# A change to a kernel

A Trainium2 kernel in raw Bass for eight cores. Each change is traced through the code before it is run; then its result is given, and at the end why.

## The inputs

From the reference program:

~~~python
kernel_name = 'mk_recurrent_d1_jaxref_2048_9c1908'
def setup_inputs(seed: int = 0):
    np.random.seed(seed)
    _w = jnp.asarray
    def _L0_attn_setup():
        import jax, jax.numpy as jnp
        import numpy as np
        B, T, FEATS, HEAD = (2, 2048, 2048, 16)
        DIM_HEAD = FEATS // HEAD
        EPS = float(jnp.finfo(jnp.float32).eps)
        def _rms_norm(u, g):
            return u * jax.lax.rsqrt(jnp.mean(u * u, axis=-1, keepdims=True) + EPS) * g
        key = jax.random.key(seed)
        kx, kw = jax.random.split(key)
        x = jax.random.normal(kx, (B, T, FEATS), dtype=jnp.float32)
        W = jax.random.normal(kw, (FEATS, FEATS), dtype=jnp.float32) / np.sqrt(FEATS)
        g1 = jnp.ones((DIM_HEAD,), dtype=jnp.float32)
        g2 = jnp.ones((DIM_HEAD,), dtype=jnp.float32)
        g3 = jnp.ones((DIM_HEAD,), dtype=jnp.float32)
        return {'x': x, 'W': W, 'g1': g1, 'g2': g2, 'g3': g3}
    _L0_attn_in = _L0_attn_setup()
    def _L0_ffn_setup():
        import jax, jax.numpy as jnp
        import numpy as np
        HIDDEN = 2048
        INTER = 8192
        B, S = (4, 1024)
        def _qmatmul(x, w_int8, scale):
            y = jnp.einsum('bsh,ho->bso', x, w_int8.astype(x.dtype))
            return y * scale
        key = jax.random.key(seed)
        ks = jax.random.split(key, 7)
        x = jax.random.normal(ks[0], (B, S, HIDDEN), dtype=jnp.float32)
        w_gate = jax.random.randint(ks[1], (HIDDEN, INTER), -128, 128, dtype=jnp.int32).astype(jnp.int8)
        w_up = jax.random.randint(ks[2], (HIDDEN, INTER), -128, 128, dtype=jnp.int32).astype(jnp.int8)
        w_down = jax.random.randint(ks[3], (INTER, HIDDEN), -128, 128, dtype=jnp.int32).astype(jnp.int8)
        s_gate = jax.random.uniform(ks[4], (INTER,), dtype=jnp.float32) * 0.02 + 0.001
        s_up = jax.random.uniform(ks[5], (INTER,), dtype=jnp.float32) * 0.02 + 0.001
        s_down = jax.random.uniform(ks[6], (HIDDEN,), dtype=jnp.float32) * 0.02 + 0.001
        return {'x': x, 'w_gate': w_gate, 'w_up': w_up, 'w_down': w_down, 's_gate': s_gate, 's_up': s_up, 's_down': s_down}
    _L0_ffn_in = _L0_ffn_setup()
    _d = {
        "L0_attn_x": _L0_attn_in["x"],
        "L0_attn_W": _L0_attn_in["W"],
        "L0_attn_g1": _L0_attn_in["g1"],
        "L0_attn_g2": _L0_attn_in["g2"],
        "L0_attn_g3": _L0_attn_in["g3"],
        "L0_ffn_w_gate": _L0_ffn_in["w_gate"],
        "L0_ffn_w_up": _L0_ffn_in["w_up"],
        "L0_ffn_w_down": _L0_ffn_in["w_down"],
        "L0_ffn_s_gate": _L0_ffn_in["s_gate"],
        "L0_ffn_s_up": _L0_ffn_in["s_up"],
        "L0_ffn_s_down": _L0_ffn_in["s_down"],
    }
    _x0 = _d["L0_attn_x"]
    _d["L0_attn_x"] = jax.random.normal(jax.random.fold_in(jax.random.key(seed), 1), (4, 2048, 2048), dtype=_x0.dtype)
    del _x0
    return _d
~~~

## The kernel

This version passes the check below. Parts that the changes do not touch are left out, as marked.

~~~python
import numpy as np
import ml_dtypes
import concourse.bass as bass
import concourse.mybir as mybir
from concourse.bass_utils import run_bass_kernel_spmd
from contextlib import ExitStack
F32 = mybir.dt.float32
BF16 = mybir.dt.bfloat16
I8 = mybir.dt.int8
AF = mybir.ActivationFunctionType
AX = mybir.AxisListType
ALU = mybir.AluOpType
KB = 1024
NTB = 16
NH = 16
NT = 2048
NC = 2048
ITOT = 8192
SEMAPHORES = (
    "small_in", "consts_set", "gq_set",
# ... lines 21 to 32 stand in the diff
def build():
    nc = bass.Bass("TRN2", target_bir_lowering=False)
    x_in = nc.dram_tensor("x_in", [NT, NC], F32, kind="ExternalInput")
    wt_in = nc.dram_tensor("wt_in", [NC, NC], F32, kind="ExternalInput")
    ws_in = nc.dram_tensor("ws_in", [NC, NC], F32, kind="ExternalInput")
    g1_in = nc.dram_tensor("g1_in", [128, 1], F32, kind="ExternalInput")
    g2_in = nc.dram_tensor("g2_in", [128, 1], F32, kind="ExternalInput")
    g3_in = nc.dram_tensor("g3_in", [128, 1], F32, kind="ExternalInput")
    wgu_in = nc.dram_tensor("wgu_in", [64, 128, 2, 16, 128], I8, kind="ExternalInput")
    wd_in = nc.dram_tensor("wd_in", [64, 128, 4, 512], I8, kind="ExternalInput")
    sg_in = nc.dram_tensor("sg_in", [128, 64], F32, kind="ExternalInput")
    su_in = nc.dram_tensor("su_in", [128, 64], F32, kind="ExternalInput")
# ... lines 45 to 61 stand in the diff
    sd_bc = sb("sd_bc", [128, 2048], F32, 0)
    xr_t = [sb(f"xr_t{i}", [128, 512], F32, 8 * KB + i * 2 * KB) for i in range(4)]
    s_sb = [sb(f"s_sb{i}", [128, 512], BF16, 16 * KB + i * KB) for i in range(4)]
    dsc = [sb(f"dsc{i}", [128, 512], F32, 20 * KB + i * 2 * KB) for i in range(2)]
    dsl = [sb(f"dsl{i}", [128, 512], F32, 24 * KB + i * 2 * KB) for i in range(2)]
    outs_t = [sb(f"outs_t{i}", [128, 512], F32, 28 * KB + i * 2 * KB) for i in range(2)]
    x_t = [sb(f"x_t{i}", [128, 2048], F32, o)
# ... lines 69 to 116 stand in the diff
        sb_ld = [ctx.enter_context(nc.semaphore(f"sb_in{i}")) for i in range(4)]
        o_st = [ctx.enter_context(nc.semaphore(f"out_st{i}")) for i in range(2)]
        s_st = [sem["s_out0"], sem["s_out1"]]
        block = ctx.enter_context(nc.Block())
        def join(eng, own, n):
            eng.nop().then_inc(stage[own], 1)
# ... lines 123 to 134 stand in the diff
                    if 4 * tb + grp >= 2:
                        t.wait_ge(sem["xnT_set"], xnT_count(tb, grp) - 2)
                    bank = 4 + grp % 2
                    for kk in range(4):
                        k = grp * 4 + kk
                        mm = t.matmul(
                            PS[:, bank * 512 + kk * 128: bank * 512 + (kk + 1) * 128],
                            xn_t[tb % 2][:, 128 * k:128 * (k + 1)], ident[:, :],
                            start=True, stop=True)
                    mm.then_inc(sem["xn_turned"], 1)
            def project(tb):
                t.wait_ge(sem["xnT_set"], 4 * tb + 4)
                for fh in range(2):
                    if tb >= 1:
                        t.wait_ge(sem["rn_set"], 2 * (tb - 1) + fh + 1)
                    pofs = fh * 1024
                    for k in range(16):
                        if tb == 0 and fh == 0 and k % 2 == 0:
                            t.wait_ge(wt_ld[(k // 2) % 2], 16 * (k // 4 + 1))
                        lhsT = (xnT_lo[:, k, 128 * tb:128 * (tb + 1)] if tb < 8
                                else xnT_t[tb % 2][:, k, :])
                        for n in range(2):
                            mm = t.matmul(
                                PS[:, pofs + 512 * n: pofs + 512 * (n + 1)], lhsT,
                                whT[:, k, 1024 * fh + 512 * n: 1024 * fh + 512 * (n + 1)],
                                start=(k == 0), stop=(k == 15))
                    mm.then_inc(sem["w_done"], 1)
            for tb in range(NTB + 1):
                if tb >= 1:
                    project(tb - 1)
                if tb < NTB:
# ... lines 166 to 247 stand in the diff
                pofs = (tb % 2) * 2048
# ... lines 249 to 262 stand in the diff
            join(t, "pe", 3)
            for u in range(128):
                blk, half = divmod(u, 2)
                pg = (u % 4) * 1024
                w = wgu[blk % 4]
                if half == 0:
                    t.wait_ge(wgu_ld[blk % 4], 16 * (blk // 4 + 1))
                if u >= 4:
                    t.wait_ge(sem["fuse_set"], u - 3)
                for k in range(16):
                    t.matmul(PS[:, pg:pg + 512], w[:, 0, k, :],
                             xnT_lo[:, k, 512 * half:512 * (half + 1)],
                             start=(k == 0), stop=(k == 15))
                for k in range(16):
                    mm = t.matmul(PS[:, pg + 512:pg + 1024], w[:, 1, k, :],
                                  xnT_lo[:, k, 512 * half:512 * (half + 1)],
                                  start=(k == 0), stop=(k == 15))
                mm.then_inc(sem["gu_done"], 1)
            for grp in range(64):
                oc, q = divmod(grp, 16)
                t.wait_ge(wd_ld[grp % 8], 16 * (grp // 8 + 1))
                if grp == 15:
                    t.wait_ge(sem["fuse_set"], 128)
                for rt in range(8):
                    if q == 0 and oc == 0:
                        t.wait_ge(sem["fuse_set"], 125 + rt // 2)
                    elif q == 0:
                        t.wait_ge(sem["dn_scaled"], 8 * (oc - 1) + rt + 1)
                    for u in range(4):
                        mm = t.matmul(PS[:, 512 * rt:512 * (rt + 1)],
                                      fuse[:, 4 * q + u, 128 * rt:128 * (rt + 1)],
                                      wdb[grp % 8][:, u, :],
                                      start=(q == 0 and u == 0), stop=(q == 15 and u == 3))
                    if q == 15:
                        mm.then_inc(sem["dn_done"], 1)
                    elif rt == 7:
# ... lines 299 to 308 stand in the diff
                v.wait_ge(sem["ln_stat"], 3 * tb + 1)
                v.tensor_mul(lnst[:, 3:4], lnst[:, 2:3], lnst[:, 2:3]).then_inc(sem["ln_stat"], 1)
                v.wait_ge(sem["ln_stat"], 3 * tb + 2)
                v.tensor_scalar(lnst[:, 4:5], lnst[:, 0:1], 1.0 / 2048.0,
                                lnst[:, 3:4], ALU.mult, ALU.subtract).then_inc(sem["ln_stat"], 1)
                v.wait_ge(sem["ln_rstd"], 2 * tb + 2)
                v.tensor_scalar(lnst[:, 6:7], lnst[:, 2:3], lnst[:, 5:6],
                                -1.0, ALU.mult, ALU.mult).then_inc(sem["ln_nmr"], 1)
            def norm(tb):
                for fh in range(2):
                    i = 2 * tb + fh
                    v.wait_ge(sem["w_sq"], i + 1)
                    v.reduce_sum(
                        rmsS[:, 8 * fh:8 * (fh + 1)],
                        bass.AP(PS, 3072, [[4096, 128], [128, 8], [1, 128]]),
# ... lines 324 to 330 stand in the diff
            for tb in range(NTB + 1):
                if tb < NTB:
                    stats(tb)
                if tb >= 1:
# ... lines 335 to 387 stand in the diff
                v.wait_ge(sem["s_done"], tb + 1)
                if tb >= 2:
                    v.wait_ge(s_st[tb % 2], 16 * (tb // 2))
                v.tensor_copy(s_stage[tb % 2][:, :],
                              PS[:, (tb % 2) * 2048:(tb % 2) * 2048 + 2048]).then_inc(sem["s_staged"], 1)
            v.wait_ge(sem["s_staged"], 8)
            join(v, "dve", 3)
            for u in range(128):
                blk, half = divmod(u, 2)
                pu = (u % 4) * 1024 + 512
                v.wait_ge(sem["gu_done"], u + 1)
                v.wait_ge(sem["silu_set"], u + 1)
                v.scalar_tensor_tensor(
                    fuse[:, blk, 512 * half:512 * (half + 1)], PS[:, pu:pu + 512],
                    suv[:, blk:blk + 1], silu_t[u % 2][:, :],
                    ALU.mult, ALU.mult).then_inc(sem["fuse_set"], 1)
            v.wait_ge(sem["sd_in"], 16)
            def scale_bank(i):
                oc, rt = divmod(i, 8)
# ... lines 407 to 409 left out
                v.tensor_tensor(dsc[i % 2][:, :], PS[:, 512 * rt:512 * (rt + 1)],
                                sd_bc[:, 512 * oc:512 * (oc + 1)],
                                ALU.mult).then_inc(sem["dn_scaled"], 1)
            def gate_and_add(i):
                v.wait_ge(sem["dn_silu"], i + 1)
                v.wait_ge(sb_ld[i % 4], 16 * (i // 4 + 1))
                v.tensor_tensor(dsc[i % 2][:, :], dsl[i % 2][:, :], s_sb[i % 4][:, :],
                                ALU.mult).then_inc(sem["dn_gated"], 1)
                v.wait_ge(xr_ld[i % 4], 16 * (i // 4 + 1))
                if i >= 2:
                    v.wait_ge(o_st[i % 2], 16 * (i // 2))
                v.wait_ge(sem["dn_gated"], i + 1)
                v.tensor_tensor(outs_t[i % 2][:, :], dsc[i % 2][:, :], xr_t[i % 4][:, :],
                                ALU.add).then_inc(sem["dn_out"], 1)
            for oc in range(4):
                scale_bank(8 * oc)
                for rt in range(8):
                    if rt < 7:
                        scale_bank(8 * oc + rt + 1)
# ... lines 429 to 435 stand in the diff
                    s.wait_ge(sem["ln_sums"], tb)
                    s.wait_ge(sem["ln_nmr"], tb)
                s.activation(xsq[:, :], x_t[tb % 3][:, :], AF.Square, bias=0.0, scale=1.0,
                             accum_out=lnst[:, 0:1]).then_inc(sem["ln_sq"], 1)
                s.wait_ge(sem["ln_sq"], tb + 1)
                s.activation(xsq[:, :], x_t[tb % 3][:, :], AF.Identity, bias=0.0, scale=1.0,
                             accum_out=lnst[:, 1:2]).then_inc(sem["ln_sums"], 1)
                s.wait_ge(sem["ln_stat"], 3 * tb + 3)
                s.activation(lnst[:, 5:6], lnst[:, 4:5], AF.Ln,
                             bias=consts[:, C_EPSLN:C_EPSLN + 1], scale=1.0).then_inc(sem["ln_rstd"], 1)
                s.wait_ge(sem["ln_rstd"], 2 * tb + 1)
                s.activation(lnst[:, 5:6], lnst[:, 5:6], AF.Exp, bias=0.0,
                             scale=consts[:, C_NHALF:C_NHALF + 1]).then_inc(sem["ln_rstd"], 1)
# ... lines 449 to 452 left out
                s.activation(xn_t[tb % 2][:, :], x_t[tb % 3][:, :], AF.Identity,
                             bias=lnst[:, 6:7], scale=lnst[:, 5:6]).then_inc(sem["xn_set"], 1)
            def squares(tb):
                for fh in range(2):
                    i = 2 * tb + fh
# ... lines 458 to 460 left out
                    s.activation(
                        bass.AP(PS, 3072, [[4096, 128], [1, 1024]]),
                        bass.AP(PS, fh * 1024, [[4096, 128], [1, 1024]]),
                        AF.Square, bias=0.0, scale=1.0).then_inc(sem["w_sq"], 1)
# ... lines 465 to 467 left out
                    s.activation(rsv[:, 8 * fh:8 * (fh + 1)], rmsS[:, 8 * fh:8 * (fh + 1)], AF.Ln,
                                 bias=consts[:, C_EPSRMS:C_EPSRMS + 1],
                                 scale=consts[:, C_I128:C_I128 + 1]).then_inc(sem["w_rs"], 1)
                    s.wait_ge(sem["w_rs"], 2 * i + 1)
                    s.activation(rsv[:, 8 * fh:8 * (fh + 1)], rsv[:, 8 * fh:8 * (fh + 1)], AF.Exp,
                                 bias=0.0, scale=consts[:, C_NHALF:C_NHALF + 1]).then_inc(sem["w_rs"], 1)
            def copy_xnT(tb):
                if tb >= 10:
                    s.wait_ge(sem["w_done"], 2 * (tb - 1))
                for grp in range(4):
                    bank = 4 + grp % 2
                    s.wait_ge(sem["xn_turned"], 4 * tb + grp + 1)
                    dst = (xnT_lo[:, 4 * grp:4 * (grp + 1), 128 * tb:128 * (tb + 1)] if tb < 8
                           else xnT_t[tb % 2][:, 4 * grp:4 * (grp + 1), :])
                    s.copy(dst, PS[:, bank * 512:(bank + 1) * 512]).then_inc(sem["xnT_set"], 1)
            for tb in range(NTB + 1):
                if tb < NTB:
                    layernorm(tb)
                if tb >= 1:
                    squares(tb - 1)
                if tb < NTB:
                    copy_xnT(tb)
# ... lines 490 to 531 stand in the diff
                blk = u // 2
                pg = (u % 4) * 1024
                s.wait_ge(sem["gu_done"], u + 1)
                if u >= 2:
                    s.wait_ge(sem["fuse_set"], u - 1)
                s.activation(silu_t[u % 2][:, :], PS[:, pg:pg + 512], AF.Silu,
                             bias=0.0, scale=sgv[:, blk:blk + 1]).then_inc(sem["silu_set"], 1)
            for i in range(32):
                s.wait_ge(sem["dn_scaled"], i + 1)
                if i >= 2:
                    s.wait_ge(sem["dn_gated"], i - 1)
                s.activation(dsl[i % 2][:, :], dsc[i % 2][:, :], AF.Silu,
                             bias=0.0, scale=1.0).then_inc(sem["dn_silu"], 1)
        @block.sync
        def sp_queue(y):
            y.dma_start(out=gv[:, 0:1], in_=g1_in.ap()).then_inc(sem["small_in"], 16)
            y.dma_start(out=gv[:, 1:2], in_=g2_in.ap()).then_inc(sem["small_in"], 16)
# ... lines 549 to 554 stand in the diff
                    y.wait_ge(sem["xn_set"], tb - 2)
                y.dma_start(out=x_t[tb % 3][:, :],
                            in_=x_in[128 * tb:128 * (tb + 1), :]).then_inc(x_ld[tb % 3], 16)
# ... lines 558 to 563 stand in the diff
                y.dma_start(out=s_dram[128 * tb:128 * (tb + 1), :],
                            in_=s_stage[tb % 2][:, :]).then_inc(s_st[tb % 2], 16)
            y.wait_ge(s_st[0], 64)
            y.wait_ge(s_st[1], 64)
            join(y, "sp", 3)
            y.wait_ge(sem["gu_done"], 128)
            y.dma_start(out=sd_bc[:, :],
                        in_=bass.AP(sd_in, 0, [[0, 128], [1, 2048]])).then_inc(sem["sd_in"], 16)
            def load_x_and_s(i):
                oc, rt = divmod(i, 8)
                y.dma_start(out=xr_t[i % 4][:, :],
# ... lines 575 to 581 left out
            for i in range(32):
                oc, rt = divmod(i, 8)
                y.wait_ge(sem["dn_out"], i + 1)
                y.dma_start(out=out_hbm[128 * rt:128 * (rt + 1), 512 * oc:512 * (oc + 1)],
                            in_=outs_t[i % 2][:, :]).then_inc(o_st[i % 2], 16)
                if i + 4 < 32:
                    load_x_and_s(i + 4)
            y.wait_ge(o_st[0], 256)
            y.wait_ge(o_st[1], 256)
        @block.gpsimd
        def pool(g):
            g.memset(consts[:, C_EPSLN:C_EPSLN + 1], 1e-5).then_inc(sem["consts_set"], 1)
# ... lines 594 to 603 stand in the diff
                g.dma_start(out=whT[:, 2 * kk:2 * kk + 2, :],
                            in_=wt_in[256 * kk:256 * (kk + 1), :].rearrange(
                                "(k p) c -> p k c", k=2)).then_inc(wt_ld[kk % 2], 16)
# ... lines 607 to 623 stand in the diff
                    g.wait_ge(sem["gu_done"], 2 * (blk - 3))
                    g.wait_ge(wgu_ld[blk % 4], 16 * (blk // 4))
                g.dma_start(out=wgu[blk % 4][:, :, :, :],
                            in_=wgu_in[blk, :, :, :, :]).then_inc(wgu_ld[blk % 4], 16)
            for grp in range(64):
                if grp < 8:
                    g.wait_ge(sem["gu_done"], 2 * (61 + grp // 2))
                else:
                    seen = grp - 7
                    g.wait_ge(sem["dn_group"], seen - seen // 16)
                    if seen % 16 == 0:
                        g.wait_ge(sem["dn_done"], seen // 2)
                    g.wait_ge(wd_ld[grp % 8], 16 * (grp // 8))
                g.dma_start(out=wdb[grp % 8][:, :, :],
                            in_=wd_in[grp, :, :, :]).then_inc(wd_ld[grp % 8], 16)
# ... lines 639 to 644 left out
def kernel(L0_attn_x, L0_attn_W, L0_attn_g1, L0_attn_g2, L0_attn_g3,
# ... lines 646 to 665 left out
    ident = np.eye(128).astype(ml_dtypes.bfloat16)
    common = {
        "wt_in": wt, "ws_in": W, "g1_in": g1, "g2_in": g2, "g3_in": g3,
        "wgu_in": wgu, "wd_in": wd4, "sg_in": sgv, "su_in": suv,
        "sd_in": sd, "id_in": ident,
    }
    in_maps = []
    for c in range(8):
# ... lines 674 to 676 left out
        else:
            xc = np.ascontiguousarray(np.concatenate([x[b][1024:], x[b][:1024]], axis=0))
# ... lines 679 to 686 left out
~~~

## The check

Each version is built for the chip and then run in the instruction-level simulator with its race detector on. The run must end, and the outputs must be finite and agree with the reference within bounds. A version can fail by a data race, a semaphore race, a deadlock, NaN or inf, wrong values, a read of memory that it has not written, or a refusal by the build. The simulator fills memory that was never written with NaN and refuses most reads of bytes that still belong to an earlier tile.

## Change 1, to the kernel above

~~~diff
--- before.py
+++ after.py
@@ -21,12 +21,11 @@
     "x_in0", "x_in1", "x_in2", "wt_lo", "wt_hi",
     "ln_sq", "ln_sums", "ln_stat", "ln_rstd", "ln_nmr", "xn_set", "xn_turned", "xnT_set",
     "w_done", "w_sq", "w_red", "w_rs", "rn_set",
-    "rn_turned", "rnT_set", "rnTq_set", "att_done", "exp_done",
-    "emb_set", "emf_set", "eng_set", "lns_set", "nm_diff", "nmu_set",
-    "cs_done", "vv2_set", "y1_done", "cs_copied", "cs_scaled", "s_own", "s_all", "rs_set",
-    "fcol_set", "fbf_set", "vv1_set", "f_turned", "frow_set", "fbc_done", "fbc_set",
-    "scy1_set", "y2_done", "scy2_set", "y_set",
-    "ws_lo_in", "ws_hi_in", "s_done", "s_staged", "s_out0", "s_out1",
+    "shift_max", "shift_set",
+    "rnT_in", "rnTq_set", "att_done", "exp_done",
+    "cs_done", "cs_copied", "s_all", "rs_set", "f_out", "f_in", "vv1_set",
+    "y1_done", "y1s_set", "y2_done", "y_set",
+    "s_done", "s_staged", "s_out0", "s_out1",
     "sd_in", "gu_done", "silu_set", "fuse_set",
     "dn_group", "dn_done", "dn_scaled", "dn_silu", "dn_gated", "dn_out",
 )
@@ -45,17 +44,16 @@
     sd_in = nc.dram_tensor("sd_in", [1, NC], F32, kind="ExternalInput")
     id_in = nc.dram_tensor("id_in", [128, 128], BF16, kind="ExternalInput")
     out_hbm = nc.dram_tensor("out", [1024, NC], F32, kind="ExternalOutput")
+    f_dram = nc.dram_tensor("f_dram", [NH, 1024], F32, kind="Internal")
     s_dram = nc.dram_tensor("s_dram", [1024, NC], BF16, kind="Internal")
     base = (nc.sbuf_base + 31) & ~31
     def sb(name, shape, dtype, off):
         return nc.alloc_sbuf_tensor_at(name, shape, dtype, offset=base + off)
     xnT_lo = sb("xnT_lo", [128, 16, 1024], BF16, 0)
-    whT = sb("whT", [128, 16, 2048], BF16, 32 * KB)
-    Ei = sb("Ei", [128, 16, 1024], BF16, 32 * KB)
-    ws_hi = sb("ws_hi", [128, 8, 2048], BF16, 32 * KB)
-    y_st = sb("y_st", [128, 16, 1024], BF16, 64 * KB)
+    rn = sb("rn", [128, 16, 2048], BF16, 32 * KB)
+    whT = sb("whT", [128, 16, 2048], BF16, 96 * KB)
+    E = sb("E", [128, 24, 1024], BF16, 96 * KB)
     fuse = sb("fuse", [128, 64, 1024], BF16, 32 * KB)
-    rn = sb("rn", [128, 16, 2048], BF16, 96 * KB)
     wgu = [sb(f"wgu{i}", [128, 2, 16, 128], BF16, 160 * KB + i * 8 * KB) for i in range(4)]
     wdb = [sb(f"wdb{i}", [128, 4, 512], BF16, 160 * KB + i * 4 * KB) for i in range(8)]
     silu_t = [sb(f"silu_t{i}", [128, 512], F32, 192 * KB + 2 * KB * i) for i in range(2)]
@@ -69,48 +67,41 @@
            for i, o in enumerate((160 * KB, 168 * KB, 192 * KB))]
     xn_t = [sb(f"xn_t{i}", [128, 2048], BF16, 176 * KB + i * 4 * KB) for i in range(2)]
     xnT_t = [sb(f"xnT_t{i}", [128, 16, 128], BF16, 184 * KB + i * 4 * KB) for i in range(2)]
-    rnT = sb("rnT", [128, 2048], BF16, 160 * KB)
-    rnTq = sb("rnTq", [128, 2048], BF16, 164 * KB)
-    vv1 = sb("vv1", [128, 16, 128], BF16, 168 * KB)
-    vv2 = sb("vv2", [128, 16, 128], BF16, 172 * KB)
-    escr = sb("escr", [128, 1024], BF16, 176 * KB)
-    frow = sb("frow", [1, 1024], BF16, 178 * KB)
-    scY1 = sb("scY1", [128, 1024], F32, 180 * KB)
-    scY2 = sb("scY2", [128, 1024], F32, 184 * KB)
-    f_bc = sb("f_bc", [128, 1024], F32, 188 * KB)
-    ws_lo = sb("ws_lo", [128, 8, 2048], BF16, 160 * KB)
+    rnT = [sb(f"rnT{i}", [128, 16, 128], BF16, 144 * KB + i * 4 * KB) for i in range(2)]
+    rnTq = [sb(f"rnTq{i}", [128, 16, 128], BF16, 152 * KB + i * 4 * KB) for i in range(2)]
+    vv1 = sb("vv1", [128, 16, 128], BF16, 160 * KB)
+    escr = sb("escr", [128, 1024], BF16, 164 * KB)
+    f_bc = sb("f_bc", [128, 1024], F32, 168 * KB)
+    y1s = sb("y1s", [128, 1024], F32, 172 * KB)
+    ws = [sb(f"ws{i}", [128, 2048], BF16, o * KB) for i, o in enumerate(
+        (176, 180, 184, 188, 192, 196, 128, 132, 136, 140, 144, 148, 152, 156, 164, 203))]
     xsq = sb("xsq", [128, 2048], BF16, 203 * KB)
-    s_stage = [sb(f"s_stage{i}", [128, 2048], BF16, 192 * KB + i * 4 * KB) for i in range(2)]
+    s_stage = [sb(f"s_stage{i}", [128, 2048], BF16, 96 * KB + i * 4 * KB) for i in range(2)]
     sml = 200 * KB
     consts = sb("consts", [128, 8], F32, sml)
     gv = sb("gv", [128, 4], F32, sml + 64)
     lnst = sb("lnst", [128, 8], F32, sml + 128)
-    nM = sb("nM", [128, 16], F32, sml + 192)
-    S1 = sb("S1", [128, 16], F32, sml + 256)
-    S2 = sb("S2", [128, 16], F32, sml + 320)
-    Sc = sb("Sc", [128, 16], F32, sml + 384)
-    rS = sb("rS", [128, 16], F32, sml + 448)
-    eMf = sb("eMf", [128, 16], F32, sml + 512)
-    eNg = sb("eNg", [128, 16], F32, sml + 576)
-    eMb = sb("eMb", [128, 16], BF16, sml + 640)
-    cs_sb = sb("cs_sb", [128, 8], F32, sml + 704)
-    fcol = sb("fcol", [128, 8], F32, sml + 768)
-    fbf = sb("fbf", [128, 8], BF16, sml + 832)
+    S1 = [sb(f"S1_{i}", [128, 16], F32, sml + 192 + 64 * i) for i in range(2)]
+    S2 = [sb(f"S2_{i}", [128, 16], F32, sml + 320 + 64 * i) for i in range(2)]
+    Sc = sb("Sc", [128, 16], F32, sml + 448)
+    rS = sb("rS", [128, 16], F32, sml + 512)
+    shift = sb("shift", [128, 2], F32, sml + 576)
+    ones_c = sb("ones_c", [128, 1], BF16, sml + 640)
     rmsS = sb("rmsS", [128, 16], F32, sml + 896)
     rsv = sb("rsv", [128, 16], F32, sml + 960)
     sgv = sb("sgv", [128, 64], F32, sml + 1024)
     suv = sb("suv", [128, 64], F32, sml + 1280)
     ident = sb("ident", [128, 128], BF16, sml + 1536)
-    ones1 = sb("ones1", [1, 128], BF16, sml + 1792)
-    nMu = sb("nMu", [128, 16], F32, sml + 2688)
-    C_EPSLN, C_EPSRMS, C_NHALF, C_I128, C_NEG1 = range(5)
+    gr1 = sb("gr1", [128, 128], F32, sml + 1792)
+    gr2 = sb("gr2", [128, 128], F32, sml + 2304)
+    C_EPSLN, C_EPSRMS, C_NHALF, C_I128 = range(4)
     with ExitStack() as ctx:
         PS = ctx.enter_context(nc.psum_tensor("PS", [128, 4096], F32))
         sem = {n: ctx.enter_context(nc.semaphore(n)) for n in SEMAPHORES}
         stage = {e: ctx.enter_context(nc.semaphore("stage_" + e)) for e in ("pe", "dve", "act", "sp", "pool")}
         x_ld = [sem["x_in0"], sem["x_in1"], sem["x_in2"]]
         wt_ld = [sem["wt_lo"], sem["wt_hi"]]
-        ws_ld = [sem["ws_lo_in"], sem["ws_hi_in"]]
+        ws_ld = [ctx.enter_context(nc.semaphore(f"ws_in{i}")) for i in range(16)]
         wgu_ld = [ctx.enter_context(nc.semaphore(f"wgu_in{i}")) for i in range(4)]
         wd_ld = [ctx.enter_context(nc.semaphore(f"wd_in{i}")) for i in range(8)]
         xr_ld = [ctx.enter_context(nc.semaphore(f"xr_in{i}")) for i in range(4)]
@@ -123,12 +114,23 @@
             for e in stage:
                 if e != own:
                     eng.wait_ge(stage[e], n)
+        SLOTS = 24
+        def row_block(row):
+            return (row + 8) % 16
+        def slot_of(s):
+            if s < 16:
+                return 8 + s // 2, 8 * (s % 2)
+            return s - 16, 0
+        def e_slot(h, row):
+            return (16 * h + row) % 24
+        def y_before(s):
+            return 3 * s - 2 * min(max(s - 17, 0), 4)
         def xnT_count(tb, grp):
             return 4 * tb + grp + 1
         @block.tensor
         def pe(t):
-            t.wait_ge(sem["small_in"], 96)
-            t.wait_ge(sem["consts_set"], 8)
+            t.wait_ge(sem["small_in"], 128)
+            t.wait_ge(sem["consts_set"], 6)
             def turn_xn(tb):
                 t.wait_ge(sem["xn_set"], tb + 1)
                 for grp in range(4):
@@ -166,82 +168,57 @@
                     turn_xn(tb)
             t.wait_ge(sem["w_done"], 32)
             join(t, "pe", 1)
+            def y_matmul(h, m):
+                row, n = divmod(m % 32, 2)
+                if m == 0:
+                    t.wait_ge(sem["cs_copied"], h + 1)
+                    if h == NH - 1:
+                        t.wait_ge(sem["exp_done"], SLOTS * NH)
+                if m == 32:
+                    t.wait_ge(sem["vv1_set"], h + 1)
+                    if h >= 1:
+                        t.wait_ge(sem["y_set"], h)
+                Eh = E[:, e_slot(h, row), 512 * n:512 * (n + 1)]
+                if m < 32:
+                    mm = t.matmul(PS[:, 2048 + 512 * n:2560 + 512 * n],
+                                  rn[:, h, 128 * row_block(row):128 * (row_block(row) + 1)], Eh,
+                                  start=(row == 0), stop=(row == 15))
+                    if m == 31:
+                        mm.then_inc(sem["y1_done"], 1)
+                else:
+                    mm = t.matmul(PS[:, 3072 + 512 * n:3584 + 512 * n],
+                                  vv1[:, row_block(row), :], Eh,
+                                  start=(row == 0), stop=(row == 15))
+                    if m == 63:
+                        mm.then_inc(sem["y2_done"], 1)
             for h in range(NH):
-                for grp in range(4):
-                    if 4 * h + grp >= 2:
-                        t.wait_ge(sem["rnT_set"], 4 * h + grp - 1)
-                    if h >= 1:
-                        if grp % 2 == 1:
-                            t.wait_ge(sem["cs_copied"], h)
-                        else:
-                            t.wait_ge(sem["exp_done"], 16 * h)
-                    bank = 4 if grp % 2 == 0 else 7
-                    for kk in range(4):
-                        jc = grp * 4 + kk
+                t.wait_ge(sem["rnTq_set"], h + 1)
+                for s in range(SLOTS):
+                    if SLOTS * h + s >= 2:
+                        t.wait_ge(sem["exp_done"], SLOTS * h + s - 1)
+                    rb, first = slot_of(s)
+                    for n in range(2):
                         mm = t.matmul(
-                            PS[:, bank * 512 + kk * 128: bank * 512 + (kk + 1) * 128],
-                            rn[:, jc, 128 * h:128 * (h + 1)], ident[:, :],
-                            start=True, stop=True)
-                    mm.then_inc(sem["rn_turned"], 1)
-                t.wait_ge(sem["rnTq_set"], h + 1)
-                for rb in range(16):
-                    width = 1024 if rb < 8 else 2048
-                    pofs = (rb % 2) * width
-                    if rb == 0 and h >= 1:
-                        t.wait_ge(sem["scy1_set"], h)
-                    elif rb == 1 and h >= 1:
-                        t.wait_ge(sem["scy2_set"], h)
-                    elif rb == 8:
-                        t.wait_ge(sem["exp_done"], 16 * h + 8)
-                    elif rb == 9:
-                        t.wait_ge(sem["exp_done"], 16 * h + 8)
-                        if h >= 1:
-                            t.wait_ge(sem["fbc_set"], h)
-                        t.wait_ge(sem["rnT_set"], 4 * h + 4)
-                    elif rb >= 2:
-                        t.wait_ge(sem["exp_done"], 16 * h + rb - 1)
-                    for n in range(width // 512):
-                        mm = t.matmul(
-                            PS[:, pofs + 512 * n: pofs + 512 * (n + 1)],
-                            rnTq[:, 128 * rb:128 * (rb + 1)],
-                            rnT[:, 512 * n:512 * (n + 1)],
+                            PS[:, 1024 * (s % 2) + 512 * n:1024 * (s % 2) + 512 * (n + 1)],
+                            rnTq[h % 2][:, rb, :],
+                            rnT[h % 2][:, first + 4 * n:first + 4 * (n + 1), :],
                             start=True, stop=True)
                     mm.then_inc(sem["att_done"], 1)
-                t.wait_ge(sem["emb_set"], h + 1)
-                for jb in range(8):
-                    for rb in range(8, 16):
-                        mm = t.matmul(
-                            PS[:, 3584 + jb:3584 + jb + 1],
-                            Ei[:, rb, 128 * jb:128 * (jb + 1)],
-                            eMb[:, rb:rb + 1],
-                            start=(rb == 8), stop=(rb == 15))
-                mm.then_inc(sem["cs_done"], 1)
-                t.wait_ge(sem["vv2_set"], h + 1)
-                t.wait_ge(sem["exp_done"], 16 * h + 16)
-                for rb in range(16):
-                    for n in range(2):
-                        mm = t.matmul(PS[:, 512 * n:512 * (n + 1)],
-                                      vv2[:, rb, :], Ei[:, rb, 512 * n:512 * (n + 1)],
-                                      start=(rb == 0), stop=(rb == 15))
-                mm.then_inc(sem["y1_done"], 1)
-                t.wait_ge(sem["fbf_set"], h + 1)
-                for jb in range(8):
-                    mm = t.matmul(
-                        PS[0:1, 2560 + 128 * jb:2560 + 128 * (jb + 1)],
-                        fbf[:, jb:jb + 1], ident[:, :], start=True, stop=True)
-                mm.then_inc(sem["f_turned"], 1)
-                t.wait_ge(sem["frow_set"], h + 1)
-                t.matmul(PS[:, 2560:3072], ones1[0:1, :], frow[0:1, 0:512],
-                         start=True, stop=True)
-                t.matmul(PS[:, 3072:3584], ones1[0:1, :], frow[0:1, 512:1024],
-                         start=True, stop=True).then_inc(sem["fbc_done"], 1)
-                t.wait_ge(sem["vv1_set"], h + 1)
-                for rb in range(16):
-                    for n in range(2):
-                        mm = t.matmul(PS[:, 1024 + 512 * n:1024 + 512 * (n + 1)],
-                                      vv1[:, rb, :], Ei[:, rb, 512 * n:512 * (n + 1)],
-                                      start=(rb == 0), stop=(rb == 15))
-                mm.then_inc(sem["y2_done"], 1)
+                    if 17 <= s <= 20:
+                        if s == 17 and h >= 1:
+                            t.wait_ge(sem["y1s_set"], h)
+                        for jb in range(2 * (s - 17), 2 * (s - 16)):
+                            for row in range(8):
+                                mm = t.matmul(PS[:, 2048 + jb:2049 + jb],
+                                              E[:, e_slot(h, row), 128 * jb:128 * (jb + 1)],
+                                              ones_c[:, :], start=(row == 0), stop=(row == 7))
+                        if s == 20:
+                            mm.then_inc(sem["cs_done"], 1)
+                    if h >= 1:
+                        for m in range(y_before(s), y_before(s + 1)):
+                            y_matmul(h - 1, m)
+            for m in range(64):
+                y_matmul(NH - 1, m)
             t.wait_ge(sem["y2_done"], NH)
             join(t, "pe", 2)
             for tb in range(8):
@@ -249,14 +226,13 @@
                 if tb >= 2:
                     t.wait_ge(sem["s_staged"], tb - 1)
                 for fc in range(16):
-                    if tb == 0 and fc % 2 == 0:
-                        t.wait_ge(ws_ld[(fc // 2) % 2], 16 * (fc // 4 + 1))
-                    lhsT = y_st[:, fc, 128 * tb:128 * (tb + 1)]
-                    rhs_t = ws_lo if fc < 8 else ws_hi
+                    if tb == 0:
+                        t.wait_ge(ws_ld[fc], 16)
+                    lhsT = rn[:, fc, 128 * tb:128 * (tb + 1)]
                     for n in range(4):
                         mm = t.matmul(
                             PS[:, pofs + 512 * n:pofs + 512 * (n + 1)],
-                            lhsT, rhs_t[:, fc % 8, 512 * n:512 * (n + 1)],
+                            lhsT, ws[fc][:, 512 * n:512 * (n + 1)],
                             start=(fc == 0), stop=(fc == 15))
                 mm.then_inc(sem["s_done"], 1)
             t.wait_ge(sem["s_done"], 8)
@@ -299,10 +275,22 @@
                         mm.then_inc(sem["dn_group"], 1)
         @block.vector
         def dve(v):
-            v.wait_ge(sem["small_in"], 96)
+            v.wait_ge(sem["small_in"], 128)
             v.tensor_mul(gv[:, 2:3], gv[:, 0:1], gv[:, 1:2]).then_inc(sem["gq_set"], 1)
             v.wait_ge(sem["gq_set"], 1)
             v.tensor_scalar_mul(gv[:, 2:3], gv[:, 2:3], 0.08838834764831843).then_inc(sem["gq_set"], 1)
+            v.tensor_mul(gr1[:, :], gr1[:, :], gr2[:, :]).then_inc(sem["shift_max"], 1)
+            v.wait_ge(sem["shift_max"], 1)
+            v.tensor_scalar_mul(gr2[:, :], gr1[:, :], -1.0).then_inc(sem["shift_max"], 1)
+            v.wait_ge(sem["shift_max"], 2)
+            v.tensor_tensor(gr1[:, :], gr1[:, :], gr2[:, :], ALU.max).then_inc(sem["shift_max"], 1)
+            v.wait_ge(sem["shift_max"], 3)
+            v.reduce_max(shift[:, 0:1], gr1[:, :], axis=AX.X).then_inc(sem["shift_max"], 1)
+            v.wait_ge(sem["shift_max"], 4)
+            v.tensor_scalar(shift[:, 0:1], shift[:, 0:1], -(128.0 ** 0.5), 64.0,
+                            ALU.mult, ALU.add).then_inc(sem["shift_set"], 1)
+            v.wait_ge(sem["shift_set"], 1)
+            v.tensor_scalar_min(shift[:, 1:2], shift[:, 0:1], 0.0).then_inc(sem["shift_set"], 1)
             def stats(tb):
                 v.wait_ge(sem["ln_sums"], tb + 1)
                 v.tensor_scalar_mul(lnst[:, 2:3], lnst[:, 1:2], 1.0 / 2048.0).then_inc(sem["ln_stat"], 1)
@@ -324,7 +312,7 @@
                         axis=AX.X).then_inc(sem["w_red"], 1)
                     v.wait_ge(sem["w_rs"], 2 * i + 2)
                     v.tensor_tensor(
-                        bass.AP(rn, tb * 2048 + fh * 1024, [[32768, 128], [128, 8], [1, 128]]),
+                        bass.AP(rn, 8 * fh * 2048 + tb * 128, [[32768, 128], [2048, 8], [1, 128]]),
                         bass.AP(PS, fh * 1024, [[4096, 128], [128, 8], [1, 128]]),
                         bass.AP(rsv, 8 * fh, [[16, 128], [1, 8], [0, 128]]),
                         ALU.mult).then_inc(sem["rn_set"], 1)
@@ -335,53 +323,51 @@
                     norm(tb - 1)
             v.wait_ge(sem["rn_set"], 32)
             join(v, "dve", 1)
-            for h in range(NH):
-                v.wait_ge(sem["rnT_set"], 4 * h + 4)
-                v.tensor_scalar_mul(rnTq[:, :], rnT[:, :], gv[:, 2:3]).then_inc(sem["rnTq_set"], 1)
-                v.wait_ge(sem["lns_set"], h + 1)
-                v.tensor_sub(nM[:, :], nMu[:, :], nM[:, :]).then_inc(sem["nm_diff"], 1)
-                v.wait_ge(sem["nm_diff"], h + 1)
-                v.tensor_scalar_min(nMu[:, :], nM[:, :], 0.0).then_inc(sem["nmu_set"], 1)
-                v.wait_ge(sem["emf_set"], h + 1)
-                for rb in range(16):
-                    op = v.tensor_scalar_mul(vv2[:, rb, :], rn[:, rb, 128 * h:128 * (h + 1)],
-                                             eMf[:, rb:rb + 1])
-                op.then_inc(sem["vv2_set"], 1)
-                v.wait_ge(sem["cs_done"], h + 1)
-                v.wait_ge(sem["eng_set"], h + 1)
-                v.tensor_copy(cs_sb[:, :], PS[:, 3584:3592]).then_inc(sem["cs_copied"], 1)
+            def turned_and_scaled(h):
+                v.wait_ge(sem["rnT_in"], 16 * (h + 1))
+                v.tensor_scalar_mul(rnTq[h % 2][:, :, :], rnT[h % 2][:, :, :],
+                                    gv[:, 2:3]).then_inc(sem["rnTq_set"], 1)
+            def sums_and_values(h):
+                v.wait_ge(sem["exp_done"], SLOTS * (h + 1))
                 v.wait_ge(sem["cs_copied"], h + 1)
-                v.tensor_mul(cs_sb[:, :], cs_sb[:, :], eNg[:, 0:8]).then_inc(sem["cs_scaled"], 1)
-                v.wait_ge(sem["cs_scaled"], h + 1)
-                v.tensor_add(Sc[:, 0:8], S1[:, 0:8], cs_sb[:, :]).then_inc(sem["s_own"], 1)
-                v.tensor_add(Sc[:, 8:16], S1[:, 8:16], S2[:, 8:16]).then_inc(sem["s_all"], 1)
-                v.wait_ge(sem["s_own"], h + 1)
+                v.tensor_add(Sc[:, :], S1[h % 2][:, :], S2[h % 2][:, :]).then_inc(sem["s_all"], 1)
                 v.wait_ge(sem["s_all"], h + 1)
+                if h >= 1:
+                    v.wait_ge(sem["f_out"], 16 * h)
                 v.reciprocal(rS[:, :], Sc[:, :]).then_inc(sem["rs_set"], 1)
                 v.wait_ge(sem["rs_set"], h + 1)
-                v.tensor_mul(fcol[:, :], eNg[:, 0:8], rS[:, 0:8]).then_inc(sem["fcol_set"], 1)
-                v.wait_ge(sem["fcol_set"], h + 1)
-                v.tensor_copy(fbf[:, :], fcol[:, :]).then_inc(sem["fbf_set"], 1)
+                v.tensor_tensor(vv1[:, :, :],
+                                bass.AP(rn, h * 2048, [[32768, 128], [128, 16], [1, 128]]),
+                                bass.AP(rS, 0, [[16, 128], [1, 16], [0, 128]]),
+                                ALU.mult).then_inc(sem["vv1_set"], 1)
+            def row_part(h):
+                v.wait_ge(sem["f_in"], 16 * (h + 1))
+                v.wait_ge(sem["y1_done"], h + 1)
+                v.scalar_tensor_tensor(
+                    bass.AP(y1s, 0, [[1024, 128], [128, 8], [1, 128]]),
+                    bass.AP(PS, 2048, [[4096, 128], [128, 8], [1, 128]]), gv[:, 3:4],
+                    bass.AP(f_bc, 0, [[1024, 128], [1, 8], [8, 128]]),
+                    ALU.mult, ALU.mult).then_inc(sem["y1s_set"], 1)
+            def column_part(h):
+                v.wait_ge(sem["y1s_set"], h + 1)
+                v.wait_ge(sem["y2_done"], h + 1)
+                v.scalar_tensor_tensor(
+                    rn[:, h, 0:1024], PS[:, 3072:4096], gv[:, 3:4], y1s[:, :],
+                    ALU.mult, ALU.add).then_inc(sem["y_set"], 1)
+            turned_and_scaled(0)
+            for h in range(NH + 1):
                 if h >= 1:
-                    v.wait_ge(sem["y2_done"], h)
-                for rb in range(16):
-                    op = v.tensor_scalar_mul(vv1[:, rb, :], rn[:, rb, 128 * h:128 * (h + 1)],
-                                             rS[:, rb:rb + 1])
-                op.then_inc(sem["vv1_set"], 1)
-                v.wait_ge(sem["f_turned"], h + 1)
-                v.tensor_copy(frow[:, :], PS[0:1, 2560:3584]).then_inc(sem["frow_set"], 1)
-                v.wait_ge(sem["fbc_done"], h + 1)
-                v.tensor_copy(f_bc[:, :], PS[:, 2560:3584]).then_inc(sem["fbc_set"], 1)
-                v.wait_ge(sem["fbc_set"], h + 1)
-                v.wait_ge(sem["y1_done"], h + 1)
-                v.tensor_tensor(scY1[:, :], PS[:, 0:1024], f_bc[:, :],
-                                ALU.mult).then_inc(sem["scy1_set"], 1)
-                v.wait_ge(sem["scy1_set"], h + 1)
-                v.wait_ge(sem["y2_done"], h + 1)
-                v.tensor_tensor(scY2[:, :], scY1[:, :], PS[:, 1024:2048],
-                                ALU.add).then_inc(sem["scy2_set"], 1)
-                v.wait_ge(sem["scy2_set"], h + 1)
-                v.tensor_scalar_mul(y_st[:, h, :], scY2[:, :], gv[:, 3:4]).then_inc(sem["y_set"], 1)
+                    sums_and_values(h - 1)
+                    row_part(h - 1)
+                if h < NH:
+                    v.wait_ge(sem["cs_done"], h + 1)
+                    v.tensor_copy(S2[h % 2][:, 0:8], PS[:, 2048:2056]).then_inc(sem["cs_copied"], 1)
+                if h + 1 < NH:
+                    if h >= 1:
+                        v.wait_ge(sem["att_done"], SLOTS * h)
+                    turned_and_scaled(h + 1)
+                if h >= 1:
+                    column_part(h - 1)
             v.wait_ge(sem["y_set"], NH)
             join(v, "dve", 2)
             for tb in range(8):
@@ -429,7 +415,7 @@
                     gate_and_add(8 * oc + rt)
         @block.scalar
         def act(s):
-            s.wait_ge(sem["consts_set"], 8)
+            s.wait_ge(sem["consts_set"], 6)
             def layernorm(tb):
                 s.wait_ge(x_ld[tb % 3], 16 * (tb // 3 + 1))
                 if tb >= 1:
@@ -490,42 +476,19 @@
             s.wait_ge(sem["xnT_set"], 64)
             s.wait_ge(sem["w_rs"], 64)
             join(s, "act", 1)
+            s.wait_ge(sem["shift_set"], 2)
             for h in range(NH):
-                if h >= 1:
-                    s.wait_ge(sem["y2_done"], h)
-                for grp in range(4):
-                    bank = 4 if grp % 2 == 0 else 7
-                    s.wait_ge(sem["rn_turned"], 4 * h + grp + 1)
-                    s.copy(rnT[:, 512 * grp:512 * (grp + 1)],
-                           PS[:, bank * 512:(bank + 1) * 512]).then_inc(sem["rnT_set"], 1)
-                if h >= 1:
-                    s.wait_ge(sem["s_all"], h)
-                    s.wait_ge(sem["nmu_set"], h)
-                for rb in range(16):
-                    pofs = (rb % 2) * (1024 if rb < 8 else 2048)
-                    s.wait_ge(sem["att_done"], 16 * h + rb + 1)
-                    own = s.activation(
-                        Ei[:, rb, :], PS[:, pofs:pofs + 1024], AF.Exp,
-                        bias=nMu[:, rb:rb + 1], scale=1.0, accum_out=S1[:, rb:rb + 1])
-                    if rb < 8:
-                        own.then_inc(sem["exp_done"], 1)
-                        continue
-                    if rb > 8:
-                        s.wait_ge(sem["exp_done"], 16 * h + rb)
-                    s.activation(
-                        escr[:, :], PS[:, pofs + 1024:pofs + 2048], AF.Exp,
-                        bias=nMu[:, rb:rb + 1], scale=1.0,
-                        accum_out=S2[:, rb:rb + 1]).then_inc(sem["exp_done"], 1)
-                s.activation(eMb[:, :], nMu[:, :], AF.Exp, bias=0.0,
-                             scale=consts[:, C_NEG1:C_NEG1 + 1]).then_inc(sem["emb_set"], 1)
-                s.activation(eMf[:, :], nMu[:, :], AF.Exp, bias=0.0,
-                             scale=consts[:, C_NEG1:C_NEG1 + 1]).then_inc(sem["emf_set"], 1)
-                s.activation(eNg[:, :], nMu[:, :], AF.Exp, bias=0.0,
-                             scale=1.0).then_inc(sem["eng_set"], 1)
-                s.wait_ge(sem["exp_done"], 16 * h + 16)
-                s.activation(nM[:, :], S1[:, :], AF.Ln, bias=0.0,
-                             scale=1.0).then_inc(sem["lns_set"], 1)
-            s.wait_ge(sem["lns_set"], NH)
+                for sl in range(SLOTS):
+                    rb, first = slot_of(sl)
+                    s.wait_ge(sem["att_done"], SLOTS * h + sl + 1)
+                    if first:
+                        dst, total = escr[:, :], S2[h % 2][:, rb:rb + 1]
+                    else:
+                        dst, total = E[:, e_slot(h, (rb + 8) % 16), :], S1[h % 2][:, rb:rb + 1]
+                    s.activation(dst, PS[:, 1024 * (sl % 2):1024 * (sl % 2 + 1)], AF.Exp,
+                                 bias=shift[:, 1:2], scale=1.0,
+                                 accum_out=total).then_inc(sem["exp_done"], 1)
+            s.wait_ge(sem["exp_done"], SLOTS * NH)
             join(s, "act", 2)
             join(s, "act", 3)
             for u in range(128):
@@ -549,6 +512,8 @@
             y.dma_start(out=gv[:, 3:4], in_=g3_in.ap()).then_inc(sem["small_in"], 16)
             y.dma_start(out=sgv[:, :], in_=sg_in.ap()).then_inc(sem["small_in"], 16)
             y.dma_start(out=suv[:, :], in_=su_in.ap()).then_inc(sem["small_in"], 16)
+            y.dma_start(out=gr1[:, :], in_=bass.AP(g1_in, 0, [[0, 128], [1, 128]])).then_inc(sem["small_in"], 16)
+            y.dma_start(out=gr2[:, :], in_=bass.AP(g2_in, 0, [[0, 128], [1, 128]])).then_inc(sem["small_in"], 16)
             y.dma_start(out=ident[:, :], in_=id_in.ap()).then_inc(sem["small_in"], 16)
             for tb in range(NTB):
                 if tb >= 3:
@@ -558,6 +523,26 @@
             for i in range(3):
                 y.wait_ge(x_ld[i], 16 * ((NTB - i + 2) // 3))
             join(y, "sp", 1)
+            def turn(h):
+                y.dma_start_transpose(
+                    out=rnT[h % 2][:, :, :], in_=rn[:, h, :]).then_inc(sem["rnT_in"], 16)
+            turn(0)
+            for h in range(NH + 1):
+                if h >= 1:
+                    y.wait_ge(sem["rs_set"], h)
+                    y.dma_start(out=bass.AP(f_dram, 1024 * (h - 1), [[8, 128], [1, 8]]),
+                                in_=rS[:, 0:8]).then_inc(sem["f_out"], 16)
+                    y.wait_ge(sem["f_out"], 16 * h)
+                    if h >= 2:
+                        y.wait_ge(sem["y1s_set"], h - 1)
+                    y.dma_start(out=f_bc[:, :],
+                                in_=bass.AP(f_dram, 1024 * (h - 1),
+                                            [[0, 128], [1, 1024]])).then_inc(sem["f_in"], 16)
+                if h + 1 < NH:
+                    if h >= 1:
+                        y.wait_ge(sem["att_done"], SLOTS * h)
+                    turn(h + 1)
+            y.wait_ge(sem["f_in"], 16 * NH)
             join(y, "sp", 2)
             for tb in range(8):
                 y.wait_ge(sem["s_staged"], tb + 1)
@@ -594,10 +579,8 @@
             g.memset(consts[:, C_EPSRMS:C_EPSRMS + 1], 1.1920928955078125e-07).then_inc(sem["consts_set"], 1)
             g.memset(consts[:, C_NHALF:C_NHALF + 1], -0.5).then_inc(sem["consts_set"], 1)
             g.memset(consts[:, C_I128:C_I128 + 1], 1.0 / 128.0).then_inc(sem["consts_set"], 1)
-            g.memset(consts[:, C_NEG1:C_NEG1 + 1], -1.0).then_inc(sem["consts_set"], 1)
-            g.memset(ones1[:, :], 1.0).then_inc(sem["consts_set"], 1)
+            g.memset(ones_c[:, :], 1.0).then_inc(sem["consts_set"], 1)
             g.memset(lnst[:, :], 0.0).then_inc(sem["consts_set"], 1)
-            g.memset(nMu[:, :], 0.0).then_inc(sem["consts_set"], 1)
             for kk in range(8):
                 if kk >= 2:
                     g.wait_ge(wt_ld[kk % 2], 16 * (kk // 2))
@@ -607,17 +590,20 @@
             g.wait_ge(wt_ld[0], 64)
             g.wait_ge(wt_ld[1], 64)
             join(g, "pool", 1)
+            for fc in range(16):
+                if fc < 6:
+                    if fc >= 1:
+                        g.wait_ge(sem["y_set"], 2 * fc)
+                elif fc == 6:
+                    g.wait_ge(sem["y_set"], NH - 1)
+                    g.wait_ge(sem["att_done"], SLOTS * NH)
+                elif fc == 14:
+                    g.wait_ge(sem["exp_done"], SLOTS * NH)
+                g.dma_start(out=ws[fc][:, :],
+                            in_=ws_in[128 * fc:128 * (fc + 1), :]).then_inc(ws_ld[fc], 16)
+            for fc in range(16):
+                g.wait_ge(ws_ld[fc], 16)
             join(g, "pool", 2)
-            for kk in range(8):
-                dst = ws_lo if kk < 4 else ws_hi
-                ko = 2 * (kk % 4)
-                if kk >= 2:
-                    g.wait_ge(ws_ld[kk % 2], 16 * (kk // 2))
-                g.dma_start(out=dst[:, ko:ko + 2, :],
-                            in_=ws_in[256 * kk:256 * (kk + 1), :].rearrange(
-                                "(k p) c -> p k c", k=2)).then_inc(ws_ld[kk % 2], 16)
-            g.wait_ge(ws_ld[0], 64)
-            g.wait_ge(ws_ld[1], 64)
             join(g, "pool", 3)
             for blk in range(64):
                 if blk >= 4:
~~~

### Trace

1. Hunks in order.
- Semaphore list: the per-head shift and f_turned families go; `shift_max`, `shift_set`, `rnT_in`, `f_out`, `f_in`, `y1s_set` arrive.
- Buffers: `f_dram`; `rn` moves to 32-96 KB with heads as middle dim; `E` is a 24-slot ring at 96-144 KB; `rnT`/`rnTq` doubled at 144-160; `vv1`, `escr`, `f_bc`, `y1s` at 160-176; sixteen `ws` rows; `s_stage` at 96; small tiles.
- PE: scores in banks 0-3, column sums in bank 4, y1 in banks 4-5, y2 in banks 6-7, y of head h-1 interleaved with scores of head h.
- DVE: constant shift, new `rn` indexing, four helper functions per head.
- ACT: 24 exps per head.
- SP: two more small loads, DMA transposes, an f round trip through DRAM.
- Pool: six consts, `ws` loaded during stage 2.

2. Counts. `small_in` receives gv 0, 1, 3, sgv, suv, gr1, gr2, ident: 8 x 16 = 128, as waited. `consts_set` receives four consts columns, `ones_c` and `lnst`: 6, as waited. Each step of the shift chain waits for the one before (`shift_max` 1 to 4, `shift_set` 1). With unit gains the shift is min(0, 64 - 11.3) = 0, and exp(11.3) is about 8e4, which is finite. Closed.

3. Layout of `rn`. The write is `8 * fh * 2048 + tb * 128` with `[2048, 8], [1, 128]`: head 8*fh+i, block tb. y1 reads `rn[:, h, 128 * row_block(row)...]` and vv1 reads `h * 2048` with `[128, 16]`. They agree.

4. Do E slots get overwritten too early? Head h row r lands on slot (16h+r)%24. For r < 8 the previous tenant is head h-2 row r+8, whose y matmuls finish in PE head h-1, before any score of head h. For r = 8+r', the tenant is head h-1 row r', read last at m = 33+2r'. The exp runs after score s = 16+r', before which y matmuls below y_before(s) were issued: y_before(16) = 48 against 34 needed; y_before(23) = 69-8 = 61 against 48. The skill's TensorE page has matmuls complete in program order, so `att_done` covers them. Closed.

5. Are E rows written when read? Column sums at s=17 follow `exp_done` >= 24h+16, which covers slots 0..15, hence rows 0..7. y of head h-1 starts at s=0 with `exp_done` >= 24h-1, and row 15 (m=30) comes at s=10, after 24h+9. For head 15, m=0 waits for 384. Closed.

6. PSUM banks. Score s reuses the pair of s-2 after `exp_done` 24h+s-1. Bank 4: y1 of head h-1 ends at s=10; DVE reads it in `row_part`; column sums at s=17 wait for `y1s_set` >= h; DVE copies after `cs_done`; the next y1 waits for `cs_copied`. Banks 6-7: m=32 waits `y_set` >= h, so `column_part` has read. Each column-sum group ends before the next starts in its bank, so cleared bits do no harm. The y totals: y_before(24) = 72-8 = 64. Closed.

7. `escr` and the sums. The old wait between two `escr` writes has gone. At sl=3 ACT waits for `att_done` 24h+4, whose score waited for `exp_done` 24h+2, which covers sl=1. `S1[h%2]` is rewritten by head h after `rnTq_set` h+1, which DVE issues in iteration h-1 after `sums_and_values(h-2)`. Closed.

8. The f trip. DRAM index 8p+jb holds `rS[p, jb]`; the read of `f_bc` with `[1, 8], [8, 128]` takes jb+8j for token 128jb+j. SP waits for `f_out` before reading back, and from h=2 waits for `y1s_set` h-1 before overwriting `f_bc`. `rS` is rewritten only after `f_out` 16h. At most one DMA is outstanding on each of these two semaphores. Closed.

9. `rnT_in`. SP issues `turn(0)`, then enters the loop. For h=0 the f block is skipped, `if h + 1 < NH` holds and `if h >= 1` fails, so `turn(1)` is issued at once. Both carry `.then_inc(sem["rnT_in"], 16)`. DVE runs `turned_and_scaled(0)` with `v.wait_ge(sem["rnT_in"], 16 * (h + 1))`, that is 16. Does anything put turn(0)'s completion before turn(1)'s increments? There is no wait on SP between them, and no consumer handshake. The skill's DMA page says that two DMAs in flight sharing one semaphore can meet a wait for 16 with a mixture of their increments, and that the same queue does not give completion order. So the wait at 16 can be met partly by turn(1), while part of `rnT[0]` is not yet there. The hazard stands.

10. Do later turns share it? At h=1, SP first waits `rs_set` >= 1, issued by DVE in iteration 1, after `turned_and_scaled(1)` waited for `rnT_in` 32 in iteration 0. So turn(2) starts when turns 0 and 1 are complete, and the same holds onward. Only the first pair is exposed. Elsewhere partial waits are guarded: `wt_ld` has two semaphores and explicit waits before reuse, and `small_in` is waited only at its full total.

11. Transpose operands: bf16, partitions 128, destination SBUF, issued from SP, a single stream. These meet the DMA page's constraints. Whether the builder accepts a three-dimensional `out` is not settled by the printed lines. The block order k, then token, fits `rnT[:, rb, :]`.

12. Deadlock. PE head h needs `rnTq_set` h+1 from DVE iteration h-1, which needs `cs_done` h (s=20 of head h-1) and turn(h). SP's turn(h) needs `rs_set` h-1 and `f_out`, both earlier. `row_part(h-1)` needs y1 at s=10 of head h, already startable. No cycle.

13. `ws` loads. Rows 6-13 overlay 128-160 KB after `y_set` 15 and all scores. Head 15 uses slots (240+row)%24 = 0..15, at 96-128 KB, and head 14's y is done. Row 14 over `escr` waits for the last exp. `s_stage` over E follows the stage-2 join. Closed.

14. Weighing: data flow, ring reuse, banks and stages close. The one fault is at the first head: two transposes in flight on `rnT_in` with a wait at 16, on every run of the program structure, whatever the timing. The forecast is that the race detector reports a semaphore race there; a builder refusal of the transpose form is the lesser alternative.

Verdict before the run: it fails with a semaphore race (chance of passing: 13 in 100).

### Result

The version failed with a semaphore race.

~~~text
SemaphoreRace: DVE (I-12083) waits for semaphore $123 rnT_in >= 16, which can be met by SP (I-15039) (incremented it to 16) and also by SP (I-15040) (incremented it to 32): on hardware the wait may pass after either.
~~~

## Trying a fix

Step 9 found this fault: DVE's wait for `rnT_in` >= 16 is the one in `turned_and_scaled(0)`; SP's I-15039 and I-15040 are `turn(0)` and `turn(1)`. SP needs a wait at 16 between them; step 10 shows that later turns are already ordered.

~~~diff
--- before.py
+++ after.py
@@ -528,4 +528,5 @@
                     out=rnT[h % 2][:, :, :], in_=rn[:, h, :]).then_inc(sem["rnT_in"], 16)
             turn(0)
+            y.wait_ge(sem["rnT_in"], 16)
             for h in range(NH + 1):
                 if h >= 1:
~~~

`turn(1)` is now issued only after all 16 counts of `turn(0)`, so its increments follow those that DVE's first wait counts. `turn(0)` needs nothing from later SP work, so the new wait adds no cycle. `f_out` and `f_in` have their own handshakes, and no total changes. What remains is a second fault hidden by the first: the block order of the transpose, the values, or an ordering in the rebuilt head loop. Chance of passing: 83 in 100.

The patched version passed the check.

The run confirms that one wait after `turn(0)` removes the race and that the counts and values pass. It is a cure, though the patched version was not run on a chip. It gives up the overlap of `turn(0)` and `turn(1)`; the double buffers stay. One semaphore per `rnT` buffer, with the count in DVE's wait changed to match, is another place to mend and would keep that overlap.

## Why change 1 failed

An increment that a wait for at least a count did not include is safe when it is ordered after the wait or after the increments that the wait counted. The Trainium skill's DMA page gives the reason to order it: two DMAs in flight on one semaphore mix their per-engine increments. Before the change no DMA filled `rnT`; ACT's copies did, and counted on `rnT_set` one after another.

By that page a chip could be harmed: DVE could scale a `rnT[0]` that has only partly landed (not run).

The trace in hindsight. The forecast before the first run was right. Step 9 decided it, and step 10 correctly confined the fault to the first pair, which is why a single wait outside the loop is enough.

Among the recounts, 128 for `small_in`, 6 for `consts_set`, and 48, 61 and 64 for `y_before(16)`, `y_before(23)` and `y_before(24)` hold.

Step 11 left open whether the builder takes the three-dimensional `out` of the transpose; the patched version keeps that operand and passes, so it is accepted. The trace named no second fault, and the run of the patched version showed none.

To carry over. When a change double-buffers DMA loads that count on one semaphore, unroll the first trips of the issuing loop: a wait guarded by `if h >= 1` leaves two loads in flight, and a wait for the first one's count can be met by the second.
